# A change to a kernel

A Trainium2 kernel in Tile for eight cores. Each change is traced through the code before it is run; then its result is given, and at the end why.

## The inputs

From the reference program:

~~~python
kernel_name = 'mk_decoder_preln_d1_seqx_r4_0d1588'
~~~

The reference program's inputs, by name, type and shape, before any split over the cores:

~~~text
x: bfloat16 [4, 512, 256]
ctx_1024: bfloat16 [4, 512, 256]
fside_Bx1xSxS2_0: bfloat16 [4, 1, 512, 512]
L0_attn_Wq: bfloat16 [256, 256]
L0_attn_Wk: bfloat16 [256, 256]
L0_attn_Wv: bfloat16 [256, 256]
L0_attn_q_gamma: bfloat16 [16]
L0_attn_q_beta: bfloat16 [16]
L0_attn_k_gamma: bfloat16 [16]
L0_attn_k_beta: bfloat16 [16]
L0_attn_Wo: bfloat16 [256, 256]
L0_attn_bo: bfloat16 [256]
L0_xattn_Wq: bfloat16 [1024, 256]
L0_xattn_Wk: bfloat16 [1024, 256]
L0_xattn_Wv: bfloat16 [1024, 256]
L0_xattn_Wo: bfloat16 [256, 1024]
L0_ffn_gate_w: bfloat16 [256, 8]
L0_ffn_gate_up_w: bfloat16 [8, 256, 1024]
L0_ffn_down_w: bfloat16 [8, 512, 256]
~~~

## The kernel

This version passes the check below.

~~~python
import math
import numpy as np
import ml_dtypes
import concourse.bass as bass
import concourse.tile as tile
from concourse import mybir
from concourse.kernels.custom_comms.mesh import tile_mesh_allgather_device
F32 = mybir.dt.float32
BF = mybir.dt.bfloat16
U32 = mybir.dt.uint32
ALU = mybir.AluOpType
ACTF = mybir.ActivationFunctionType
AX = mybir.AxisListType
S, D, H, HD = 512, 256, 16, 16
EPS = 1e-5
SLOT_TILES = [[0, 3, 1, 2], [1, 2, 0, 3]]
def input_shard_spec():
    b = ("core_a", "core_b")
    return {
        "x": (b, None, None),
        "ctx_1024": (b, None, None),
        "fside_Bx1xSxS2_0": (b, None, None, None),
    }
def _host_tables():
    pos = np.arange(S, dtype=np.float32)[:, None]
    di = np.arange(0, HD, 2, dtype=np.float32) / HD
    theta = pos * np.exp(-di * math.log(10000.0)).astype(np.float32)
    cos = np.repeat(np.cos(theta), 2, axis=1)
    sin = np.repeat(np.sin(theta), 2, axis=1)
    sgn = np.concatenate([-np.ones(8), np.ones(8)]).astype(np.float32)[None, :]
    cs = np.stack([cos, sin * sgn], axis=1)
    t = np.zeros((2, 128, 4 * 2 * HD + 2), np.float32)
    for h in range(2):
        t[h, :, :128] = np.stack([cs[k * 128:(k + 1) * 128] for k in SLOT_TILES[h]], axis=1).reshape(128, 128)
    t[1, :, 128] = 1.0
    t[0, :, 129] = 1.0
    return t.reshape(256, -1)
def kernel(tc, ins, outs):
    nc = tc.nc
    V, A, G, T, SY = nc.vector, nc.scalar, nc.gpsimd, nc.tensor, nc.sync
    x_d = ins["x"][0]
    ctx_d = ins["ctx_1024"][0]
    mask_d = ins["fside_Bx1xSxS2_0"][0, 0]
    bf = ml_dtypes.bfloat16
    tab_c = nc.inline_tensor(_host_tables(), name="tab_c")
    chead = np.eye(128) - np.kron(np.eye(8), np.full((16, 16), 1 / 16.0))
    cst_c = nc.inline_tensor(np.concatenate([np.eye(128), chead, np.triu(np.ones((128, 128)))], 1).astype(bf), name="cst_c")
    iota_c = nc.inline_tensor(np.tile(np.arange(8, dtype=np.float32), (128, 1)), name="iota_c")
    A.preload_act_table_set("natural_log_exp_and_others")
    h = SY.partition_id() % 2
    offs = [h * 128, (3 - h) * 128, (1 - h) * 128, (2 + h) * 128]
    ha = A.partition_id() % 2
    offa = [ha * 128, (3 - ha) * 128, (1 - ha) * 128, (2 + ha) * 128]
    hg = G.partition_id() % 2
    offg = [hg * 128, (3 - hg) * 128, (1 - hg) * 128, (2 + hg) * 128]
    with tc.sbuf_pool(name="const", bufs=1) as cp, tc.sbuf_pool(name="work", bufs=2) as wp, \
            tc.psum_pool(name="ps", bufs=2) as pp:
        def ps_s():
            return pp.tile([128, 2, 512], F32, name="s")
        xs = cp.tile([128, 4, D], BF, name="xs")
        cst = cp.tile([128, 3, 128], BF, name="cst")
        wn = [cp.tile([128, 2, D], BF, name="wn%d" % i) for i in range(3)]
        tab = cp.tile([128, 130], F32, name="tab")
        gb = cp.tile([128, 4, HD], BF, name="gb")
        bo = cp.tile([128, D], BF, name="bo")
        iota = cp.tile([128, 8], F32, name="iota")
        gw = cp.tile([128, 2, 8], BF, name="gw")
        def load_w(eng, i, n):
            eng.dma_start(out=wn[i][:], in_=ins[n][:, :].rearrange("(t p) d -> p t d", p=128))
        def load_gb(eng, i, n):
            eng.dma_start(out=gb[:, i, :], in_=ins[n][:].unsqueeze(0).to_broadcast([128, HD]))
        SY.dma_start(out=xs[:, 0, :], in_=x_d[bass.ds(offs[0], 128), :])
        A.dma_start(out=cst[:].rearrange("p a b -> p (a b)"), in_=cst_c[:, :])
        load_w(G, 1, "L0_attn_Wv")
        load_w(SY, 0, "L0_attn_Wk")
        load_w(A, 2, "L0_attn_Wq")
        G.dma_start(out=xs[:, 2, :], in_=x_d[bass.ds(offg[2], 128), :])
        A.dma_start(out=tab[:], in_=tab_c[bass.ds(ha * 128, 128), :])
        load_gb(SY, 0, "L0_attn_k_gamma")
        load_gb(A, 2, "L0_attn_q_gamma")
        load_gb(SY, 1, "L0_attn_k_beta")
        load_gb(A, 3, "L0_attn_q_beta")
        A.dma_start(out=xs[:, 1, :], in_=x_d[bass.ds(offa[1], 128), :])
        G.dma_start(out=xs[:, 3, :], in_=x_d[bass.ds(offg[3], 128), :])
        G.dma_start(out=bo[:], in_=ins["L0_attn_bo"][:].unsqueeze(0).to_broadcast([128, D]))
        G.dma_start(out=iota[:], in_=iota_c[:, :])
        G.dma_start(out=gw[:], in_=ins["L0_ffn_gate_w"][:, :].rearrange("(k p) e -> p k e", p=128))
        def load_t(name, ap, rows, cols):
            t = cp.tile([128, cols // 128, rows], BF, name=name)
            SY.dma_start_transpose(out=t[:], in_=ap)
            return t
        ctxT = load_t("ctxT", ctx_d, S, D)
        xwkT = load_t("xwkT", ins["L0_xattn_Wk"][:, :], 1024, D)
        xwvT = load_t("xwvT", ins["L0_xattn_Wv"][:, :], 1024, D)
        mT = cp.tile([128, 4, 256], BF, name="mT")
        for s in range(2):
            SY.dma_start_transpose(out=mT[:, :, s * 128:(s + 1) * 128], in_=mask_d[bass.ds(offs[s], 128), :])
        woT = load_t("woT", ins["L0_attn_Wo"][:, :], D, D)
        xwqT = load_t("xwqT", ins["L0_xattn_Wq"][:, :], 1024, D)
        xwoT = load_t("xwoT", ins["L0_xattn_Wo"][:, :], D, 1024)
        wgu = cp.tile([128, 8, 2, 1024], BF, name="wgu")
        wdn = cp.tile([128, 8, 4, D], BF, name="wdn")
        for e in range(8):
            SY.dma_start(out=wgu[:, e], in_=ins["L0_ffn_gate_up_w"][e].rearrange("(k p) f -> p k f", p=128))
            SY.dma_start(out=wdn[:, e], in_=ins["L0_ffn_down_w"][e].rearrange("(k p) d -> p k d", p=128))
        ident, tri = cst[:, 0], cst[:, 2]
        wz = cp.tile([128, 512], BF, name="wz")
        V.memset(wz[:], 0.0)
        pw = pp.tile([128, 512], F32, name="o")
        for _ in range(14):
            T.matmul(pw[:], wz[:, 0:128], wz[:], start=True, stop=True)
        sel = tab[:, 128:130]
        wT = cp.tile([128, 2, 768], BF, name="wT")
        for kd in range(2):
            ps = ps_s()
            for i in range(3):
                for ot in range(2):
                    c = i * 256 + ot * 128
                    T.matmul(ps[:, c // 512, c % 512:c % 512 + 128], wn[i][:, ot, kd * 128:(kd + 1) * 128], cst[:, 0 if i == 1 else 1], start=True, stop=True)
            A.copy(out=wT[:, kd, :], in_=ps[:].rearrange("p a b -> p (a b)")[:, 0:768])
        rope = tab[:, 0:128].rearrange("p (s c i) -> p s c i", s=4, c=2)
        T1 = cp.tile([128, 4, 2, HD], BF, name="T1")
        T2 = cp.tile([128, 4, 2, HD], BF, name="T2")
        T3 = cp.tile([128, 4, 2, HD], F32, name="T3")
        T3b = cp.tile([128, 4, 2, HD], F32, name="T3b")
        T3p = cp.tile([128, 6, 4, 32], BF, name="T3p")
        T3T = cp.tile([128, 6, 128], BF, name="T3T")
        def rope_tables():
            G.memset(T3p[:], 0.0)
            cosv, sinv = rope[:, :, 0, :], rope[:, :, 1, :]
            for i in range(2):
                gam, bet = gb[:, 2 * i, :], gb[:, 2 * i + 1, :]
                b4 = [128, 4, HD]
                V.tensor_tensor(out=T1[:, :, i], in0=cosv, in1=gam.unsqueeze(1).to_broadcast(b4), op=ALU.mult)
                for half in range(2):
                    lo = slice(8 * half, 8 * half + 8)
                    gp = gam.rearrange("p (a two) -> p a two", two=2)[:, :, 1 - half].unsqueeze(1).to_broadcast([128, 4, 8])
                    bp = bet.rearrange("p (a two) -> p a two", two=2)[:, :, 1 - half].unsqueeze(1).to_broadcast([128, 4, 8])
                    V.tensor_tensor(out=T2[:, :, i, lo], in0=sinv[:, :, lo], in1=gp, op=ALU.mult)
                    V.tensor_tensor(out=T3b[:, :, i, lo], in0=sinv[:, :, lo], in1=bp, op=ALU.mult)
                V.tensor_tensor(out=T3[:, :, i], in0=cosv, in1=bet.unsqueeze(1).to_broadcast(b4), op=ALU.mult)
            V.tensor_tensor(out=T3[:], in0=T3[:], in1=T3b[:], op=ALU.add)
            V.tensor_copy(out=T3p[:, 0:4, :, 0:HD], in_=T3[:, :, 0].unsqueeze(2).to_broadcast([128, 4, 4, HD]))
            for dup in range(2):
                V.tensor_copy(out=T3p[:, 4:6, :, dup * HD:(dup + 1) * HD], in_=T3[:, 0:2, 1].unsqueeze(2).to_broadcast([128, 2, 4, HD]))
            pt = pp.tile([128, 8, 128], BF, name="t")
            for u in range(6):
                T.transpose(pt[:, u, :], T3p[:, u].rearrange("p j i -> p (j i)"), ident)
            A.copy(out=T3T[:], in_=pt[:, 0:6])
            yield
        kT = cp.tile([128, 4, 4, 128], BF, name="kT")
        qT = cp.tile([128, 4, 2, 128], BF, name="qT")
        vaug = cp.tile([128, 5, H, HD + 1], BF, name="vaug")
        G.memset(vaug[:, 0:3, :, HD:HD + 1], 1.0)
        G.tensor_copy(out=vaug[:, 3, :, HD], in_=sel[:, 1:2].to_broadcast([128, H]))
        G.tensor_copy(out=vaug[:, 4, :, HD], in_=sel[:, 0:1].to_broadcast([128, H]))
        xb = cp.tile([128, 2, D], F32, name="xb")
        last_k, last_ln = [None], [None]
        mhalf = cp.tile([128, 1], F32, name="mhalf")
        G.memset(mhalf[:], -0.5)
        def stats(src):
            st = wp.tile([128, 6], F32, name="st")
            mv = wp.tile([128, 2], F32, name="mv")
            rs = wp.tile([128, 2], F32, name="rs")
            V.bn_stats(out=st[:], in_=src)
            V.bn_aggr(out=mv[:], in_=st[:])
            V.tensor_scalar(out=rs[:, 1:2], in0=mv[:, 1:2], scalar1=EPS, scalar2=None, op0=ALU.add)
            G.tensor_tensor(out=rs[:, 0:1], in0=rs[:, 1:2], in1=mhalf[:], op=ALU.pow)
            return mv, rs
        def transpose_evac(dst, src, copy=V.tensor_copy):
            pt = pp.tile([128, 2, 128], BF, name="t")
            for k in range(2):
                T.transpose(pt[:, k, :], src[:, k * 128:(k + 1) * 128], ident)
            copy(out=dst, in_=pt[:])
        def phase_a(s):
            mv, rs = stats(xs[:, s, :])
            G.tensor_scalar(out=rs[:, 1:2], in0=mv[:, 1:2], scalar1=EPS, scalar2=EPS, op0=ALU.add, op1=ALU.mult)
            xc = wp.tile([128, D], BF, name="xc")
            V.tensor_scalar(out=xc[:], in0=xs[:, s, :], scalar1=mv[:, 0:1], scalar2=None, op0=ALU.subtract)
            xcT = wp.tile([128, 2, 128], BF, name="xcT")
            yield
            transpose_evac(xcT[:], xc, A.copy if s == 0 else V.tensor_copy)
            yield
            n = 2 if s < 2 else 1
            if n == 2:
                ps = ps_s()
            else:
                ps = pp.tile([128, 1, 512], F32, name="o")
            for k in range(2):
                T.matmul(ps[:, 0, :], xcT[:, k, :], wT[:, k, 0:512], start=(k == 0), stop=(k == 1))
            if n == 2:
                for k in range(2):
                    T.matmul(ps[:, 1, 0:256], xcT[:, k, :], wT[:, k, 512:768], start=(k == 0), stop=(k == 1))
            yield
            qk = ps[:, 0:n, 0:256].rearrange("p n (h i) -> p n h i", i=HD)
            sq = wp.tile([128, n, H, HD], BF, name="sq")
            A.activation(out=sq[:], in_=qk, func=ACTF.Square)
            ss = wp.tile([128, n, H], F32, name="ss")
            V.tensor_reduce(out=ss[:], in_=sq[:], axis=AX.X, op=ALU.add)
            yield
            A.activation(out=ss[:], in_=ss[:], func=ACTF.Ln, scale=1.0 / HD, bias=rs[:, 1:2])
            last_ln[0] = A.activation(out=ss[:], in_=ss[:], func=ACTF.Exp, scale=-0.5)
            vv = ps[:, 0, 256:512].rearrange("p (h i) -> p h i", i=HD)
            if s >= 2:
                rm = wp.tile([128, 1], F32, name="rm")
                G.tensor_tensor(out=rm[:], in0=rs[:, 0:1], in1=sel[:, s - 2:s - 1], op=ALU.mult)
                A.activation(out=vaug[:, 4 if s == 2 else 3, :, 0:HD], in_=vv, func=ACTF.Copy, scale=rm[:, 0:1])
            if s < 3:
                A.activation(out=vaug[:, s, :, 0:HD], in_=vv, func=ACTF.Copy, scale=rs[:, 0:1])
            yield
            qn = wp.tile([128, n, H, HD], BF, name="qn")
            V.tensor_tensor(out=qn[:], in0=qk, in1=ss[:].unsqueeze(3).to_broadcast([128, n, H, HD]), op=ALU.mult)
            kp = wp.tile([128, H, 32], BF, name="kp")
            qp = wp.tile([128, 2, H, HD], BF, name="qp")
            for i in range(n):
                d1 = kp[:, :, 0:HD] if i == 0 else qp[:, 0]
                V.tensor_tensor(out=d1, in0=qn[:, i], in1=T1[:, s, i].unsqueeze(1).to_broadcast([128, H, HD]), op=ALU.mult)
                for half in range(2):
                    lo = slice(8 * half, 8 * half + 8)
                    d2 = kp[:, :, HD + 8 * half:HD + 8 * half + 8] if i == 0 else qp[:, 1, :, lo]
                    V.tensor_tensor(
                        out=d2,
                        in0=qn[:, i].rearrange("p h (a two) -> p h a two", two=2)[:, :, :, 1 - half],
                        in1=T2[:, s, i, lo].unsqueeze(1).to_broadcast([128, H, 8]), op=ALU.mult)
                yield
            ptk = pp.tile([128, 4, 128], BF, name="t")
            for g in range(4):
                T.transpose(ptk[:, g, :], kp[:, 4 * g:4 * g + 4, :].rearrange("p j i -> p (j i)"), ident)
            V.tensor_tensor(out=kT[:, :, s, :], in0=ptk[:], in1=T3T[:, s].unsqueeze(1).to_broadcast([128, 4, 128]), op=ALU.add)
            if n == 2:
                yield
                qq = wp.tile([128, H, 2, HD], BF, name="qq")
                for dup in range(2):
                    V.tensor_tensor(out=qq[:, :, dup, :], in0=qp[:, 0], in1=qp[:, 1], op=ALU.add)
                yield
                ptq = pp.tile([128, 4, 128], BF, name="t")
                for g in range(4):
                    T.transpose(ptq[:, g, :], qq[:, 4 * g:4 * g + 4].rearrange("p j c i -> p (j c i)"), ident)
                V.tensor_tensor(out=qT[:, :, s, :], in0=ptq[:], in1=T3T[:, 4 + s].unsqueeze(1).to_broadcast([128, 4, 128]), op=ALU.add)
                G.tensor_tensor(out=xb[:, s], in0=xs[:, s, :], in1=bo[:], op=ALU.add)
        rz1 = cp.tile([128, 2, H], F32, name="rz1")
        rzx = cp.tile([128, 2, H], F32, name="rzx")
        BLOCKS = [[(0, 0, True), (2, 4, False)], [(0, 0, False), (1, 1, True), (2, 2, False), (3, 3, False)]]
        pos = [None, None]
        def pipelined(units, depth=1):
            queue = []
            for score, value in units:
                score()
                queue.append(value)
                if len(queue) > depth:
                    yield
                    queue.pop(0)()
                    yield
            for value in queue:
                value()
                yield
        def exp_mask():
            with tc.issue_after(last_k[0].ins):
                for s in range(2):
                    A.activation(out=em[:, s], in_=mT[:, :, s * 128:(s + 1) * 128], func=ACTF.Exp)
                    yield
        def self_attn(qs):
            blocks = BLOCKS[qs]
            nb = len(blocks)
            ng = 4 // nb
            po = pos[qs] = pp.tile([128, H, HD + 1], F32, name="o")
            def unit(gp, jp):
                pb = wp.tile([128, 2, ng, nb, 128], BF, name="pb%d" % qs, bufs=4)
                def score():
                    ps = ps_s()
                    pv = ps[:].rearrange("p j (g b q) -> p j g b q", g=ng, b=nb)
                    for gg in range(ng):
                        for b, (ks, vs, diag) in enumerate(blocks):
                            for jj in range(2):
                                r = 32 * (2 * jp + jj)
                                g = gp * ng + gg
                                T.matmul(pv[:, jj, gg, b, :], kT[r:r + 32, g, ks, :], qT[r:r + 32, g, qs, :], start=True, stop=True, tile_position=(r, 0))
                    A.activation(out=pb[:].rearrange("p j g b q -> p (j g b q)"), in_=ps[:].rearrange("p a b -> p (a b)"), func=ACTF.Exp, scale=0.25)
                    for b, (ks, vs, diag) in enumerate(blocks):
                        if diag:
                            w = pb[:, :, :, b, :].rearrange("p j g q -> p (j g) q") if ng > 1 else pb[:, :, 0, b, :]
                            V.tensor_tensor(out=w, in0=w, in1=tri.unsqueeze(1).to_broadcast([128, 2 * ng, 128]), op=ALU.mult)
                def value():
                    for jj in range(2):
                        for gg in range(ng):
                            hh = 4 * (gp * ng + gg) + 2 * jp + jj
                            for b, (ks, vs, diag) in enumerate(blocks):
                                first = gp == 0 and jp == 0 and jj == 0 and gg == 0 and b == 0
                                T.matmul(po[:, hh, :], pb[:, jj, gg, b, :], vaug[:, vs, hh, :], start=first, stop=(b == nb - 1), skip_group_check=True)
                return score, value
            yield from pipelined((unit(gp, jp) for gp in range(4 // ng) for jp in range(2)), depth=2)
        x1 = cp.tile([128, 2, D], F32, name="x1")
        qxT = cp.tile([128, 2, 8, 128], BF, name="qxT")
        def ln_T(src):
            mv, rs = stats(src)
            xn = wp.tile([128, D], BF, name="xn")
            V.tensor_scalar(out=xn[:], in0=src, scalar1=mv[:, 0:1], scalar2=rs[:, 0:1], op0=ALU.subtract, op1=ALU.mult)
            return xn
        def phase_c(s):
            po = pos[s]
            V.reciprocal(out=rz1[:, s], in_=po[:, :, HD])
            on = wp.tile([128, H, HD], BF, name="on")
            V.tensor_tensor(out=on[:], in0=po[:, :, 0:HD], in1=rz1[:, s].unsqueeze(2).to_broadcast([128, H, HD]), op=ALU.mult)
            yield
            onT = wp.tile([128, 2, 128], BF, name="onT")
            transpose_evac(onT[:], on[:].rearrange("p h i -> p (h i)"))
            yield
            py = pp.tile([128, D], F32, name="t")
            for k in range(2):
                T.matmul(py[:], onT[:, k, :], woT[:, k, :], start=(k == 0), stop=(k == 1))
            V.tensor_tensor(out=x1[:, s], in0=py[:], in1=xb[:, s], op=ALU.add)
            yield
            xn = ln_T(x1[:, s])
            yield
            xnT = wp.tile([128, 2, 128], BF, name="xnT")
            transpose_evac(xnT[:], xn)
            yield
            for hf in range(2):
                pq = pp.tile([128, 4, 128], F32, name="t")
                for et in range(4):
                    for k in range(2):
                        T.matmul(pq[:, et, :], xwqT[:, k, (4 * hf + et) * 128:(4 * hf + et + 1) * 128], xnT[:, k, :], start=(k == 0), stop=(k == 1))
                V.tensor_copy(out=qxT[:, s, 4 * hf:4 * hf + 4], in_=pq[:])
                yield
        em = cp.tile([128, 2, 4, 128], BF, name="em")
        kxT = cp.tile([128, 8, S], BF, name="kxT")
        vx = cp.tile([128, 4, H, 65], BF, name="vx")
        G.memset(vx[:, :, :, 64:65], 1.0)
        def cross_k():
            for ep in range(4):
                ps = ps_s()
                for e2 in range(2):
                    et = 2 * ep + e2
                    for k in range(2):
                        T.matmul(ps[:, e2, :], xwkT[:, k, et * 128:(et + 1) * 128], ctxT[:, k, :], start=(k == 0), stop=(k == 1))
                last_k[0] = A.copy(out=kxT[:, 2 * ep:2 * ep + 2, :], in_=ps[:])
                yield
        def cross_v():
            for kt in range(4):
                ps = ps_s()
                for hf in range(2):
                    for k in range(2):
                        T.matmul(ps[:, hf, :], ctxT[:, k, kt * 128:(kt + 1) * 128], xwvT[:, k, hf * 512:(hf + 1) * 512], start=(k == 0), stop=(k == 1))
                V.tensor_copy(out=vx[:, kt, :, 0:64], in_=ps[:].rearrange("p a (h i) -> p (a h) i", i=64))
                yield
        x2 = cp.tile([128, 2, D], F32, name="x2")
        last_exp, last_pool = [None], [None]
        def cross_attn(s):
            oT = wp.tile([128, 8, 128], BF, name="oT")
            pox = [None]
            def unit(hp):
                hq, h2 = hp // 2, hp % 2
                pb = wp.tile([128, 2, 4, 128], BF, name="pbx", bufs=4)
                def score():
                    ps = ps_s()
                    pv = ps[:].rearrange("p j (k q) -> p j k q", q=128)
                    for kt in range(4):
                        for jj in range(2):
                            r = 64 * jj
                            T.matmul(pv[:, jj, kt, :], kxT[r:r + 64, hp, kt * 128:(kt + 1) * 128], qxT[r:r + 64, s, hp, :], start=True, stop=True, tile_position=(r, 0))
                    last_exp[0] = A.activation(out=pb[:].rearrange("p j k q -> p (j k q)"), in_=ps[:].rearrange("p a b -> p (a b)"), func=ACTF.Exp)
                    if hp % 2:
                        V.tensor_tensor(out=pb[:, 0], in0=pb[:, 0], in1=em[:, s], op=ALU.mult)
                        last_pool[0] = G.tensor_tensor(out=pb[:, 1], in0=pb[:, 1], in1=em[:, s], op=ALU.mult)
                    else:
                        V.tensor_tensor(out=pb[:], in0=pb[:], in1=em[:, s].unsqueeze(1).to_broadcast([128, 2, 4, 128]), op=ALU.mult)
                def value():
                    if h2 == 0:
                        pox[0] = pp.tile([128, 512], F32, name="o")
                    po = pox[0][:, 0:260].rearrange("p (j i) -> p j i", i=65)
                    for jj in range(2):
                        for kt in range(4):
                            T.matmul(po[:, 2 * h2 + jj, :], pb[:, jj, kt, :], vx[:, kt, 2 * hp + jj, :], start=(h2 == 0 and jj == 0 and kt == 0), stop=(kt == 3), skip_group_check=True)
                    if h2 == 1:
                        rz = rzx[:, s, 4 * hq:4 * hq + 4]
                        V.reciprocal(out=rz, in_=po[:, :, 64])
                        on = wp.tile([128, 4, 64], BF, name="onx")
                        V.tensor_tensor(out=on[:], in0=po[:, :, 0:64], in1=rz.unsqueeze(2).to_broadcast([128, 4, 64]), op=ALU.mult)
                        late.append((hq, on, pox[0]))
                return score, value
            def drain_late():
                hq, on, bank = late.pop(0)
                pt = bank[:, 384:512].bitcast(BF).rearrange("p (k q) -> p k q", k=2)
                for k in range(2):
                    T.transpose(pt[:, k, :], on[:, 2 * k:2 * k + 2].rearrange("p j i -> p (j i)"), ident)
                V.tensor_copy(out=oT[:, 2 * hq:2 * hq + 2, :], in_=pt)
            late = []
            for k, _ in enumerate(pipelined((unit(hp) for hp in range(8)), depth=2)):
                if late:
                    drain_late()
                yield
            while late:
                drain_late()
                yield
            py = pp.tile([128, D], F32, name="t")
            for et in range(8):
                T.matmul(py[:], oT[:, et, :], xwoT[:, et, :], start=(et == 0), stop=(et == 7))
            V.tensor_tensor(out=x2[:, s], in0=py[:], in1=x1[:, s], op=ALU.add)
            yield
        gate = cp.tile([128, 2, 8], F32, name="gate")
        xnT3 = cp.tile([128, 2, 2, 128], BF, name="xnT3")
        yb = [cp.tile([128, D], BF, name="yb%d" % s) for s in range(2)]
        def phase_e(s):
            xn = ln_T(x2[:, s])
            yield
            transpose_evac(xnT3[:, s], xn)
            yield
        def router(s):
            pl = pp.tile([128, 8], F32, name="t")
            for k in range(2):
                T.matmul(pl[:], xnT3[:, s, k, :], gw[:, k, :], start=(k == 0), stop=(k == 1))
            lg = wp.tile([128, 8], F32, name="lg")
            V.tensor_copy(out=lg[:], in_=pl[:])
            mx = wp.tile([128, 8], F32, name="mx")
            ix = wp.tile([128, 8], U32, name="ix")
            V.max(out=mx[:], in_=lg[:])
            V.max_index(out=ix[:], in_max=mx[:], in_values=lg[:])
            ixf = wp.tile([128, 2], F32, name="ixf")
            V.tensor_copy(out=ixf[:], in_=ix[:, 0:2])
            w12 = wp.tile([128, 2], F32, name="w12")
            ee = wp.tile([128, 1], F32, name="ee")
            V.tensor_tensor(out=ee[:], in0=mx[:, 1:2], in1=mx[:, 0:1], op=ALU.subtract)
            A.activation(out=ee[:], in_=ee[:], func=ACTF.Tanh, scale=0.5)
            V.tensor_scalar(out=w12[:, 0:1], in0=ee[:], scalar1=-0.5, scalar2=0.5, op0=ALU.mult, op1=ALU.add)
            V.tensor_scalar(out=w12[:, 1:2], in0=ee[:], scalar1=0.5, scalar2=0.5, op0=ALU.mult, op1=ALU.add)
            ga = wp.tile([128, 2, 8], F32, name="ga")
            for i in range(2):
                V.tensor_scalar(out=ga[:, i], in0=iota[:], scalar1=ixf[:, i:i + 1], scalar2=w12[:, i:i + 1], op0=ALU.is_equal, op1=ALU.mult)
            V.tensor_tensor(out=gate[:, s], in0=ga[:, 0], in1=ga[:, 1], op=ALU.add)
            yield
        def experts(s):
            state = {}
            def unit(e):
                def up():
                    ps = ps_s()
                    pv = ps[:].rearrange("p u (f q) -> p u f q", q=128)
                    for u in range(2):
                        for f in range(4):
                            c0 = u * 512 + f * 128
                            for k in range(2):
                                T.matmul(pv[:, u, f, :], wgu[:, e, k, c0:c0 + 128], xnT3[:, s, k, :], start=(k == 0), stop=(k == 1))
                    sg = wp.tile([128, 512], BF, name="sg")
                    hT = state[e] = wp.tile([128, 512], BF, name="hT", bufs=3)
                    A.activation(out=sg[:], in_=ps[:, 0, :], func=ACTF.Silu)
                    V.tensor_tensor(out=hT[:], in0=sg[:], in1=ps[:, 1, :], op=ALU.mult)
                def down():
                    hT = state.pop(e)
                    pd = pp.tile([128, D], F32, name="o")
                    for f in range(4):
                        T.matmul(pd[:], hT[:, f * 128:(f + 1) * 128], wdn[:, e, f, :], start=(f == 0), stop=(f == 3))
                    dst = yb[s][:] if e == 7 else x2[:, s]
                    V.scalar_tensor_tensor(out=dst, in0=pd[:], scalar=gate[:, s, e:e + 1], in1=x2[:, s], op0=ALU.mult, op1=ALU.add)
                return up, down
            yield from pipelined((unit(e) for e in range(8)), depth=1)
        def gather(s):
            every = cp.tile([128, 8, D], BF, name="every%d" % s)
            tile_mesh_allgather_device(tc, every[:], yb[s][:], "R p f -> S p R f", replica_groups=[list(range(8))])
            for r in range(8):
                t = SLOT_TILES[r % 2][s]
                eng = SY if r % 2 else A
                eng.dma_start(out=outs[0][r // 2, t * 128:(t + 1) * 128, :], in_=every[:, r, :])
        def weave(*streams):
            live = [[g, rate, first, 0.0] for g, rate, first in streams]
            turn = 0
            while live:
                for x in list(live):
                    if turn >= x[2]:
                        x[3] += x[1]
                        while x[3] >= 1:
                            x[3] -= 1
                            if next(x[0], live) is live:
                                live.remove(x)
                                break
                turn += 1
        def chain(*gens):
            for g in gens:
                yield from g
        if True:
            weave((phase_a(0), 1, 0), (rope_tables(), 1, 2), (phase_a(2), 1, 1), (cross_k(), 0.5, 5), (phase_a(1), 1, 5), (phase_a(3), 1, 7))
            weave((self_attn(0), 1, 0), (cross_v(), 1, 0))
            weave((self_attn(1), 1, 0), (exp_mask(), 0.2, 0), (phase_c(0), 0.75, 0))
            weave((cross_attn(0), 1, 0), (phase_c(1), 1, 0))
            weave((cross_attn(1), 1, 0), (phase_e(0), 1, 0))
            with tc.issue_after(last_exp[0].ins):
                pre = A.preload_act_table_set("silu_and_others")
            with tc.issue_after(pre.ins):
                weave((chain(router(0), experts(0)), 1, 0), (chain(phase_e(1), router(1)), 1, 2))
                weave((experts(1), 1, 0))
        tc.hold_ready_signals([list(range(8))], last_pool[0].ins)
        with tc.issue_after(pre.ins):
            gather(0)
            gather(1)
~~~

## The check

Each version is built for the chip and then run in the instruction-level simulator with its race detector on. The run must end, and the outputs must be finite and agree with the reference within bounds. A version can fail by a data race, a semaphore race, a deadlock, NaN or inf, wrong values, a read of memory that it has not written, or a refusal by the build. The simulator fills memory that was never written with NaN and refuses most reads of bytes that still belong to an earlier tile. Tile gives a tile its slot at its first write; tiles of one tag take their slots in the order in which the code first writes them, while other ready work may be reordered; a deadlock over slots is found when the kernel is built.

## Change 1, to the kernel above

~~~diff
--- before.py
+++ after.py
@@ -75,13 +75,13 @@
         load_w(SY, 0, "L0_attn_Wk")
         load_w(A, 2, "L0_attn_Wq")
         G.dma_start(out=xs[:, 2, :], in_=x_d[bass.ds(offg[2], 128), :])
+        SY.dma_start(out=xs[:, 1, :], in_=x_d[bass.ds(offs[1], 128), :])
         A.dma_start(out=tab[:], in_=tab_c[bass.ds(ha * 128, 128), :])
+        G.dma_start(out=xs[:, 3, :], in_=x_d[bass.ds(offg[3], 128), :])
         load_gb(SY, 0, "L0_attn_k_gamma")
         load_gb(A, 2, "L0_attn_q_gamma")
         load_gb(SY, 1, "L0_attn_k_beta")
         load_gb(A, 3, "L0_attn_q_beta")
-        A.dma_start(out=xs[:, 1, :], in_=x_d[bass.ds(offa[1], 128), :])
-        G.dma_start(out=xs[:, 3, :], in_=x_d[bass.ds(offg[3], 128), :])
         G.dma_start(out=bo[:], in_=ins["L0_attn_bo"][:].unsqueeze(0).to_broadcast([128, D]))
         G.dma_start(out=iota[:], in_=iota_c[:, :])
         G.dma_start(out=gw[:], in_=ins["L0_ffn_gate_w"][:, :].rearrange("(k p) e -> p k e", p=128))
@@ -117,7 +117,7 @@
                 for ot in range(2):
                     c = i * 256 + ot * 128
                     T.matmul(ps[:, c // 512, c % 512:c % 512 + 128], wn[i][:, ot, kd * 128:(kd + 1) * 128], cst[:, 0 if i == 1 else 1], start=True, stop=True)
-            A.copy(out=wT[:, kd, :], in_=ps[:].rearrange("p a b -> p (a b)")[:, 0:768])
+            (V.tensor_copy if kd else A.copy)(out=wT[:, kd, :], in_=ps[:].rearrange("p a b -> p (a b)")[:, 0:768])
         rope = tab[:, 0:128].rearrange("p (s c i) -> p s c i", s=4, c=2)
         T1 = cp.tile([128, 4, 2, HD], BF, name="T1")
         T2 = cp.tile([128, 4, 2, HD], BF, name="T2")
@@ -476,9 +476,9 @@
             for g in gens:
                 yield from g
         if True:
-            weave((phase_a(0), 1, 0), (rope_tables(), 1, 2), (phase_a(2), 1, 1), (cross_k(), 0.5, 5), (phase_a(1), 1, 5), (phase_a(3), 1, 7))
-            weave((self_attn(0), 1, 0), (cross_v(), 1, 0))
-            weave((self_attn(1), 1, 0), (exp_mask(), 0.2, 0), (phase_c(0), 0.75, 0))
+            weave((phase_a(0), 1, 0), (phase_a(2), 1, 1), (phase_a(1), 1, 3), (phase_a(3), 1, 4), (rope_tables(), 1, 5))
+            weave((self_attn(0), 1, 0), (cross_k(), 1, 0))
+            weave((self_attn(1), 1, 0), (exp_mask(), 0.2, 0), (cross_v(), 0.5, 2), (phase_c(0), 0.75, 0))
             weave((cross_attn(0), 1, 0), (phase_c(1), 1, 0))
             weave((cross_attn(1), 1, 0), (phase_e(0), 1, 0))
             with tc.issue_after(last_exp[0].ins):
~~~

### Trace

1. The hunks, in order.
   - Loads: `xs[:, 1, :]` moves from `A` with `offa[1]` to `SY` with `offs[1]`. The `xs[:, 3, :]` load stays on `G` but is issued earlier.
   - Weight fold: for kd = 1 the copy of `ps` into `wT[:, 1, :]` goes from ACT to the Vector engine.
   - Weaves: in the first, `rope_tables` moves from second place (start turn 2) to last place (start turn 5), `phase_a(1)` starts at 3 and `phase_a(3)` at 4, and `cross_k` leaves. `cross_k` joins `self_attn(0)`. `cross_v` joins the third weave at rate 0.5 from turn 2.

2. Loads. Is the register legal on its queue? `offs` is built from `SY.partition_id()`, and the new issuer is `SY`; `offg[3]` stays on `G`. Both offset lists use the expression (3 - h) * 128 for index 1, so the rows are unchanged. The four `xs` slices are still loaded, one each, before `phase_a` is traced. Nothing arises here.

3. Weight fold. For kd = 1 the source is `ps[...][:, 0:768]`, 768 fp32 across two banks, and the destination is BF in SBUF. The Trainium skill's PSUM page lets VectorE read PSUM, and its rule about narrow writes concerns outputs in PSUM only. The operand is legal. `wT` halves 0 and 1 are both written ahead of the first `T.matmul(... wT[:, k, 0:512] ...)`.

4. First weave, turn arithmetic. A stream at rate 1 gets one `next` per turn from its start turn, and in a turn the streams go in list order: `phase_a(0)`, `phase_a(2)`, `phase_a(1)`, `phase_a(3)`, `rope_tables`.
   The segments of `phase_a(0)` are:
   - turn 0: stats and `xc`
   - turn 1: `transpose_evac`
   - turn 2: the matmuls
   - turn 3: `sq` and `ss`
   - turn 4: Ln, Exp and the `vaug` writes
   - turn 5: `qn`, then the loop trip i = 0, up to the yield inside the loop
   - turn 6: trip i = 1
   - turn 7: `ptk`, and the add with `T3T[:, 0]`

5. Who writes `T1` and `T2` before turn 5? The only writers are `V.tensor_tensor(out=T1[:, :, i], ...)` and `V.tensor_tensor(out=T2[:, :, i, lo], ...)`, both inside the generator `rope_tables`. Its body does not run until its first `next`, which is gated by `if turn >= x[2]` with x[2] = 5. In turn 5 it is last in `live`, behind `phase_a(0)`.
   So in turn 5 the code first issues `in1=T1[:, s, i].unsqueeze(1)` with s = 0, i = 0, then two reads of `T2[:, 0, 0, lo]`, and only afterwards the writes of both tables.

6. Could dependency tracking repair this? Tile derives RAW, WAR and WAW from access history as instructions are traced. At the reads the history of `T1` and `T2` holds no write, so no edge makes the reads wait; the later writes become WAR successors. Reordering can therefore not place the writes first. `T1` and `T2` are single tiles in `cp`, with no earlier fill. In the previous order `rope_tables` started at turn 2 and ran to its only yield in one step, three turns ahead of this read. The first K product uses bytes never written.

7. The other readers. `phase_a(2)` started at turn 1, so its trip i = 0 falls in turn 6, after the tables. `phase_a(0)` reads `T1[:, 0, 1]` in turn 6 and `T3T` in turn 7, both after turn 5. Only the i = 0 trip of `phase_a(0)` is early, but it has three reads.

8. Tags with the earlier starts. Tag `rs` has two slots. `phase_a(1)` writes the third at turn 3, while `phase_a(0)` last reads its own at turn 4. Does this lock? Those reads need only `ss` and `ps`, neither of which depends on `phase_a(1)`, so the third write can wait. `qn` is first written at turns 5, 6, 8 and 9, and its first tile is last read at turn 6. No cycle appears.

9. Later weaves. `exp_mask` uses `last_k[0].ins` in the third weave; `cross_k` ends in the second, since `weave` runs until `live` is empty. `cross_v` fills `vx` before the fourth weave ends the third, ahead of `cross_attn(0)`. Each `ps_s()` tile is consumed in the step that fills it. These moves close.

10. Weighing. The read of `T1` and `T2` in turn 5 is fixed by list order and happens on every schedule. The forecast is a read of memory never written. The NaN it would carry into `kp` is downstream. The printed lines do not show whether the builder would object earlier to a tile read before it has a slot, so that leaves a smaller chance of a build-time stop.

Verdict before the run: it reads memory that it has not written, or goes out of bounds (chance of passing: 3 in 100).

### Result

The version read memory that it had not written, or went out of bounds.

~~~text
concourse.bass_interp.WorkerFailure: Worker process crashed during simulation: 1 (exit code 1), 2 (exit code 1), 3 (exit code 1), 4 (exit code 1), 5 (exit code 1), 6 (exit code 1), 7 (exit code 1), 8 (exit code 1)
Worker 1 raised RuntimeError: Attempt to read data for sbuf tensor T1_203 (id: 27) accessed memory that's uninitialized
(The other workers' errors are in this exception's `raised`, and on stderr.)
~~~

## Trying a fix

Step 5 found this fault. The message's `T1_203` is the tile `T1`, which workers 1 to 8 read before `rope_tables` has written it. The deciding number is the start turn 5 in `(rope_tables(), 1, 5)`: the stream comes last in that turn, behind `phase_a(0)`.

~~~diff
--- before.py
+++ after.py
@@ -477,5 +477,5 @@
                 yield from g
         if True:
-            weave((phase_a(0), 1, 0), (phase_a(2), 1, 1), (phase_a(1), 1, 3), (phase_a(3), 1, 4), (rope_tables(), 1, 5))
+            weave((phase_a(0), 1, 0), (phase_a(2), 1, 1), (phase_a(1), 1, 3), (phase_a(3), 1, 4), (rope_tables(), 1, 4))
             weave((self_attn(0), 1, 0), (cross_k(), 1, 0))
             weave((self_attn(1), 1, 0), (exp_mask(), 0.2, 0), (cross_v(), 0.5, 2), (phase_c(0), 0.75, 0))
~~~

Starting at turn 4 and still last, `rope_tables` writes `T1`, `T2` and `T3T` in its one step, before the three reads at turn 5 and the read of `T3T` at turn 7. Its tag `t` tile is used up in that step, so no slot cycle appears. The remaining risk is the early third and fourth `rs` tiles, which wait for reads traced later, and whatever the moved `cross_k` and `cross_v` hid. Both look closed. Chance of passing: 88 in 100.

The patched version passed the check.

The run confirms that a start at turn 4 puts the table writes ahead of the reads, and that the moved loads, copy and streams pass with it; no hunk was tested alone, and the patched version was not run on a chip. The patch cures the order and gives up one turn of the later start. Keeping start turn 5 but listing `rope_tables` ahead of `phase_a(0)` would by the code also put the writes first; that was not run. The cause says "workers 1 to 8 read"; the message gives the read error for Worker 1 only, and exit code 1 for the others.

## Why change 1 failed

The check fails most reads of memory that was never written, the Vector engine's read of `T1` here among them. Tile makes a read wait only for writes traced before it, so the write must come first in the order in which the code issues the two. In the first kernel `(rope_tables(), 1, 2)` protected these lines: its single step wrote both tables in turn 2.

By the code a chip would be harmed: the key product of slot 0 would use whatever bytes SBUF held, and both entries of `BLOCKS` use key slot 0. No chip run was made.

The trace in hindsight. Step 5 decided it. Steps 4 and 7 recount correctly: `phase_a(2)` reads in turn 6, and the early trip has three reads, one of `T1` and two of `T2`.

Step 10 left open whether the builder would object to a tile read before it has a slot. The first result settles this: the version was built, and the simulator stopped at the read. The slot reasoning in step 8 is supported too, as the build found no deadlock there, in the failing version or in the patched version, where `rope_tables` takes its tag `t` tile one turn earlier.

Step 9 holds as well: the patched version passed with `cross_k` and `cross_v` in their new weaves.

To carry over. When a change moves a generator that fills shared tables within a round-robin schedule, count the turn of the step that writes each table and the turn of each consumer's first read of it. In an equal turn, the list order decides which is issued first.
